# A change to a kernel

A Trainium2 kernel in raw Bass. Each change is traced through the code before it is run; then its result is given, and at the end why.

## The inputs

From the reference program:

~~~python
kernel_name = 'mk_xattn_ffn_d1_seqx_r8_822f3d'
~~~

The reference program's inputs, by name, type and shape:

~~~text
x: float32 [16, 128, 256]
ctx_2048: float32 [16, 128, 256]
L0_xattn_ssm_kernel: float32 [16, 256]
L0_xattn_D: float32 [16]
L0_ffn_w_gate: float32 [256, 8]
L0_ffn_W1: float32 [8, 256, 128]
L0_ffn_b1: float32 [8, 128]
L0_ffn_W2: float32 [8, 128, 256]
L0_ffn_b2: float32 [8, 256]
~~~

## The kernel

This version passes the check below.

~~~python
from contextlib import ExitStack
import concourse.bass as bass
from concourse import mybir
B, HD, L = 16, 128, 256
H, DH = 16, 8
E, I = 8, 128
P = 128
GB = 4
G = B // GB
NC = L // P
CB = NC * GB
TOK = GB * P
ND = DH // 2 + 1
NPAIR = ND * DH
W = DH + ND - 1
HS = 2
STEPS = H // HS
HALF = H // 2
RING = 4
ZW = 72
EPS = 1e-5
EULER = 2.718281828459045
def block_kernel(nc, x, k_src, toep_src, d_src, wgate, w1, b1t, w2, b2, out):
    F32 = mybir.dt.float32
    F32R = mybir.dt.float32r
    ALU = mybir.AluOpType
    ACT = mybir.ActivationFunctionType
    AX = mybir.AxisListType.X
    ctx = ExitStack()
    with ctx:
        def sb(name, shape, dt=F32):
            return ctx.enter_context(nc.sbuf_tensor(name, shape, dt))
        def pb(name):
            return ctx.enter_context(nc.psum_tensor(name, [P, 512], F32))
        def sem(name):
            return ctx.enter_context(nc.semaphore(name))
        toep = sb("toep", [P, H, L])
        w1h = sb("w1h", [P, NC, E, I], F32R)
        w1l = sb("w1l", [P, NC, E, I], F32R)
        w2h = sb("w2h", [P, E, L], F32R)
        w2l = sb("w2l", [P, E, L], F32R)
        wg_sb = sb("wg_sb", [P, NC, E])
        wgh = sb("wgh", [P, NC, E], F32R)
        wgl = sb("wgl", [P, NC, E], F32R)
        b1_sb = sb("b1_sb", [P, E])
        b2_sb = sb("b2_sb", [2 * E, L])
        b2h = sb("b2h", [2 * E, L], F32R)
        b2l = sb("b2l", [2 * E, L], F32R)
        d_sb = sb("d_sb", [P, H])
        ident = sb("ident", [P, P])
        ones = sb("ones", [P, P])
        rank_sb = sb("rank_sb", [P, GB, E])
        half = sb("half", [P, GB])
        euler = sb("euler", [P, GB])
        pick = sb("pick", [2 * E, E, P])
        pickr = sb("pickr", [2 * E, E, P], F32R)
        x_sb = sb("x_sb", [P, B, L])
        xn = sb("xn", [P, GB, L])
        kx = sb("kx", [P, H, NC, GB, W])
        qx = sb("qx", [P, H, NC, GB, W])
        kv = sb("kv", [P, RING, HS, CB * NPAIR])
        z = sb("z", [P, RING, HS, CB, ZW])
        o_sb = sb("o_sb", [P, CB, HD])
        st1 = sb("st1", [P, GB, 6])
        mo1 = sb("mo1", [P, 7, GB])
        rs1 = sb("rs1", [P, GB])
        sh1 = sb("sh1", [P, GB])
        st2 = sb("st2", [P, GB, 6])
        mo2 = sb("mo2", [P, 7, GB])
        rs2 = sb("rs2", [P, GB])
        sh2 = sb("sh2", [P, GB])
        xn2 = sb("xn2", [P, GB, L])
        xh = sb("xh", [P, NC, TOK], F32R)
        xl = sb("xl", [P, NC, TOK], F32R)
        lT = sb("lT", [E, TOK])
        lmax = sb("lmax", [P, GB])
        lsub = sb("lsub", [P, GB, E])
        lexp = sb("lexp", [P, GB, E])
        lsum = sb("lsum", [P, GB])
        lrec = sb("lrec", [P, GB])
        rest = sb("rest", [P, GB, E])
        second = sb("second", [P, GB])
        exp2 = sb("exp2", [P, GB])
        raw2 = sb("raw2", [P, GB])
        eq = sb("eq", [P, GB, E])
        eqr = sb("eqr", [P, GB, E])
        first = sb("first", [P, GB])
        tdif = sb("tdif", [P, GB])
        texp = sb("texp", [P, GB])
        tden = sb("tden", [P, GB])
        tw = sb("tw", [P, GB, 2])
        oh1 = sb("oh1", [P, GB, E])
        oh2 = sb("oh2", [P, GB, E])
        oh1w = sb("oh1w", [P, GB, E])
        oh2w = sb("oh2w", [P, GB, E])
        comb = sb("comb", [P, GB, E])
        combh = sb("combh", [P, GB, E], F32R)
        comb2 = sb("comb2", [P, GB, 2 * E])
        cT = sb("cT", [2 * E, TOK], F32R)
        hg = sb("hg", [P, RING, TOK])
        hw = sb("hw", [P, RING, TOK])
        hh = sb("hh", [P, E, TOK], F32R)
        hl = sb("hl", [P, E, TOK], F32R)
        diag = hg[:].rearrange("p r (q l) -> p (r q) l", l=P)
        w1_raw = hw[:].rearrange("p r (e i) -> p (r e) i", i=I).rearrange("p (c e) i -> p c e i", c=NC)
        w2_raw = hg[:].rearrange("p r (e l) -> p (r e) l", l=L)
        y_ps = [pb(f"y_ps{i}") for i in range(2)]
        m1_ps = [pb(f"m1_ps{i}") for i in range(2)]
        ob_ps = [pb(f"ob_ps{i}") for i in range(2)]
        tr_ps = [pb(f"tr_ps{i}") for i in range(2)]
        down_ps = m1_ps + ob_ps
        last_ps = y_ps + tr_ps
        x0_in = sem("x0_in")
        x_in = sem("x_in")
        kx_in = [sem(f"kx_in{i}") for i in range(2)]
        toep_in = [sem(f"toep_in{i}") for i in range(4)]
        d_in = sem("d_in")
        w_in = sem("w_in")
        stored = sem("stored")
        fill_ok = sem("fill_ok")
        consts = sem("consts")
        diag_ok = sem("diag_ok")
        toep_ok = sem("toep_ok")
        high_ok = sem("high_ok")
        low_ok = sem("low_ok")
        pick_ok = sem("pick_ok")
        moments1 = sem("moments1")
        rstd1 = sem("rstd1")
        shift1 = sem("shift1")
        xn_ok = sem("xn_ok")
        xnT_ps = sem("xnT_ps")
        qx_ok = [sem(f"qx_ok{i}") for i in range(2)]
        kv_ok = sem("kv_ok")
        y_ok = sem("y_ok")
        z_ok = sem("z_ok")
        fold1 = sem("fold1")
        fold2 = sem("fold2")
        fold3 = sem("fold3")
        o_ok = sem("o_ok")
        oT_ps = sem("oT_ps")
        x2_ok = sem("x2_ok")
        moments2 = sem("moments2")
        rstd2 = sem("rstd2")
        shift2 = sem("shift2")
        xn2_ok = sem("xn2_ok")
        x2T_ps = sem("x2T_ps")
        xh_ok = sem("xh_ok")
        xl_ok = sem("xl_ok")
        lT_ps = sem("lT_ps")
        lT_ok = sem("lT_ok")
        logit_ps = sem("logit_ps")
        route = sem("route")
        lexp_ok = sem("lexp_ok")
        exp2_ok = sem("exp2_ok")
        texp_ok = sem("texp_ok")
        cT_ps = sem("cT_ps")
        cT_ok = sem("cT_ok")
        m1_ok = sem("m1_ok")
        gelu_ok = sem("gelu_ok")
        cb_ok = sem("cb_ok")
        hw_ok = sem("hw_ok")
        hh_ok = sem("hh_ok")
        hl_ok = sem("hl_ok")
        hl2_ok = sem("hl2_ok")
        m2_ok = sem("m2_ok")
        out_ok = sem("out_ok")
        MOMENTS = 5
        PARTS = 4
        LOW_POOL = 5
        ROUTE_MAX, ROUTE_SECOND, ROUTE_PAIR = 2, 8, 16
        ROUTE = 25
        def after(eng, s, value):
            if not isinstance(value, int) or value > 0:
                eng.wait_ge(s, value)
        def batches(g, first, n):
            return bass.ds(g * GB + first, n)
        toep_rows = H // len(toep_in)
        block = ctx.enter_context(nc.Block())
        @block.sync
        def _(sp):
            def load_k(g, i):
                hs = slice(i * HALF, (i + 1) * HALF)
                src = k_src[bass.ds(g, 1), :, hs].rearrange("g p h n -> p (g h) n")
                sp.dma_start(kx[:, hs].rearrange("p h c b w -> p h (c b w)"), src).then_inc(kx_in[i], 16)
            def next_k(g):
                for i in range(2):
                    sp.wait_ge(kv_ok, g * STEPS + (i + 1) * (STEPS // 2))
                    load_k(g + 1, i)
            def store(n):
                for t in range(GB):
                    sp.wait_ge(out_ok, n * GB + t + 1)
                    sp.dma_start(out[batches(n, t, 1)].rearrange("b p l -> p b l"),
                                 x_sb[:, batches(n, t, 1), :]).then_inc(stored, 16)
            sp.dma_start(d_sb[:], d_src).then_inc(d_in, 16)
            sp.dma_start(x_sb[:, 0:GB, :], x[0:GB].rearrange("b p l -> p b l")).then_inc(x0_in, 16)
            load_k(0, 0)
            for i, s in enumerate(toep_in):
                h0 = i * toep_rows
                sp.dma_start(toep[:, h0:h0 + toep_rows, :], toep_src[:, h0:h0 + toep_rows, :]).then_inc(s, 16)
                if i == 0:
                    load_k(0, 1)
            sp.dma_start(x_sb[:, GB:B, :], x[GB:B].rearrange("b p l -> p b l")).then_inc(x_in, 16)
            for c in range(NC):
                sp.dma_start(w1_raw[:, c], w1[:, c * P:(c + 1) * P].rearrange("e p i -> p e i")).then_inc(w_in, 16)
            sp.wait_ge(toep_ok, len(toep_in))
            sp.dma_start(w2_raw[:], w2.rearrange("e i l -> i e l")).then_inc(w_in, 16)
            sp.dma_start(wg_sb[:], wgate.rearrange("(c p) e -> p c e", p=P)).then_inc(w_in, 16)
            sp.dma_start(b1_sb[:], b1t).then_inc(w_in, 16)
            sp.dma_start(b2_sb[0:E, :], b2).then_inc(w_in, 16)
            sp.dma_start(b2_sb[E:2 * E, :], b2).then_inc(w_in, 16)
            next_k(0)
            with nc.sync.Fori(1, G - 1) as g:
                next_k(g)
                store(g - 1)
            store(G - 2)
            store(G - 1)
            sp.wait_ge(stored, 16 * B)
        WEIGHTS = 7 * 16
        @block.tensor
        def _(pe):
            def product(o, parts, start, stop):
                (ah, al), (bh, bl) = parts
                nc.tensor.matmul(o, ah, bh, start=start, stop=False)
                nc.tensor.matmul(o, ah, bl, start=False, stop=False)
                return nc.tensor.matmul(o, al, bh, start=False, stop=stop)
            def inputs_T(n):
                after(pe, lT_ok, n - 1)
                after(pe, cT_ok, n - 1)
                pe.wait_ge(xn_ok, (n + 1) * GB)
                for c in range(NC):
                    for b in range(GB):
                        t = nc.tensor.transpose(tr_ps[c][:, b * P:(b + 1) * P],
                                                xn[:, b, c * P:(c + 1) * P], ident[:])
                    t.then_inc(xnT_ps, 1)
            def convolve(g, s, first=False):
                pe.wait_ge(kv_ok, g * STEPS + s + 1)
                for hh in range(HS):
                    h = s * HS + hh
                    if first and h % toep_rows == 0:
                        pe.wait_ge(toep_ok, h // toep_rows + 1)
                    after(pe, z_ok, g * H + h - 1)
                    yp, k = y_ps[h % 2], kv[:, s % RING, hh, :]
                    n = GB * NPAIR
                    nc.tensor.matmul(yp[:, 0:2 * n], toep[:, h, 0:P], k, start=True, stop=False)
                    nc.tensor.matmul(yp[:, n:2 * n], toep[:, h, P:2 * P], k[:, 0:n],
                                     start=False, stop=True).then_inc(y_ok, 1)
            def up(n, e):
                if e >= 2:
                    pe.wait_ge(gelu_ok, n * E + e - 1)
                else:
                    after(pe, out_ok, (n - 1) * GB + e + 1)
                for c in range(NC):
                    t = product(m1_ps[e % 2][:], ((w1h[:, c, e, :], w1l[:, c, e, :]), (xh[:, c, :], xl[:, c, :])),
                                c == 0, c == NC - 1)
                t.then_inc(m1_ok, 1)
            def combine_T(n):
                pe.wait_ge(route, (n + 1) * ROUTE)
                for t in range(GB):
                    last = nc.tensor.transpose(tr_ps[1][0:2 * E, t * P:(t + 1) * P], comb2[:, t, :], ident[:])
                last.then_inc(cT_ps, 1)
            def spread(n, e):
                if e == 0:
                    pe.wait_ge(cT_ok, n + 1)
                if e >= 2:
                    pe.wait_ge(hw_ok, n * E + e - 1)
                else:
                    after(pe, out_ok, n * GB + e - 1)
                nc.tensor.matmul(ob_ps[e % 2][:], pickr[:, e, :], cT[:], start=True, stop=True).then_inc(cb_ok, 1)
            def outputs(n, t, experts, last=False):
                if experts[0] == 0:
                    if last:
                        if t == 0:
                            pe.wait_ge(z_ok, (n + 1) * H)
                    elif t < 2:
                        pe.wait_ge(gelu_ok, n * E + 7 + t)
                    else:
                        pe.wait_ge(hw_ok, n * E + 5 + t)
                o = (last_ps if last else down_ps)[t][:, 0:L]
                tok = slice(t * P, (t + 1) * P)
                for e in experts:
                    if t == 0 and e < LOW_POOL:
                        pe.wait_ge(hl_ok, n * LOW_POOL + e + 1)
                    elif t == 0:
                        pe.wait_ge(hl2_ok, n * (E - LOW_POOL) + e - LOW_POOL + 1)
                    product(o, ((hh[:, e, tok], hl[:, e, tok]), (w2h[:, e, :], w2l[:, e, :])), e == 0, False)
                if experts[-1] == E - 1:
                    nc.tensor.matmul(o, cT[:, tok], b2h[:], start=False, stop=False)
                    nc.tensor.matmul(o, cT[:, tok], b2l[:], start=False, stop=True).then_inc(m2_ok, 1)
            def down(n, experts, last=False):
                for t in range(GB):
                    outputs(n, t, experts, last)
            def attention_T(g, nxt):
                pe.wait_ge(o_ok, (g + 1) * STEPS)
                for p in range(2):
                    if p == 0 and nxt:
                        pe.wait_ge(qx_ok[1], (g + 2) * NC)
                    for bb in range(2):
                        for c in range(NC):
                            t = nc.tensor.transpose(tr_ps[p][:, bb * L + c * P:bb * L + (c + 1) * P],
                                                    o_sb[:, c * GB + 2 * p + bb, :], ident[:])
                    t.then_inc(oT_ps, 1)
            def normed_T(g):
                pe.wait_ge(xn2_ok, (g + 1) * GB)
                for c in range(NC):
                    for b in range(GB):
                        t = nc.tensor.transpose(tr_ps[c][:, b * P:(b + 1) * P],
                                                xn2[:, b, c * P:(c + 1) * P], ident[:])
                    t.then_inc(x2T_ps, 1)
            def logits_T(g):
                pe.wait_ge(xl_ok, (g + 1) * NC)
                for c in range(NC):
                    m = product(tr_ps[0][0:E, :], ((wgh[:, c, :], wgl[:, c, :]), (xh[:, c, :], xl[:, c, :])),
                                c == 0, c == NC - 1)
                m.then_inc(lT_ps, 1)
            def logits(g):
                pe.wait_ge(lT_ok, g + 1)
                for t in range(GB):
                    m = nc.tensor.matmul(tr_ps[1][:, t * E:(t + 1) * E], lT[:, t * P:(t + 1) * P], ident[0:E, 0:E],
                                         start=True, stop=True)
                m.then_inc(logit_ps, 1)
            def iteration(t, prev, tail, nxt):
                n = t - 1
                if prev:
                    up(n, 3)
                    spread(n, 2)
                if tail:
                    convolve(t, 6, not prev)
                if prev:
                    up(n, 4)
                    spread(n, 3)
                    up(n, 5)
                if tail:
                    convolve(t, 7, not prev)
                if prev:
                    spread(n, 4)
                    up(n, 6)
                    spread(n, 5)
                    up(n, 7)
                if tail and nxt:
                    inputs_T(t + 1)
                if nxt:
                    convolve(t + 1, 0, not tail)
                    if not tail:
                        inputs_T(t + 1)
                if tail:
                    attention_T(t, nxt)
                if prev:
                    spread(n, 6)
                    spread(n, 7)
                if nxt:
                    convolve(t + 1, 1, not tail)
                if prev:
                    down(n, range(LOW_POOL))
                if tail:
                    normed_T(t)
                if prev:
                    outputs(n, 0, range(LOW_POOL, E))
                    outputs(n, 1, range(LOW_POOL, E))
                if tail:
                    if not prev:
                        pe.wait_ge(high_ok, PARTS)
                        pe.wait_ge(low_ok, 1)
                    logits_T(t)
                if nxt:
                    convolve(t + 1, 2, not tail)
                if prev:
                    outputs(n, 2, range(LOW_POOL, E))
                if tail:
                    logits(t)
                if prev:
                    outputs(n, 3, range(LOW_POOL, E))
                if nxt:
                    convolve(t + 1, 3, not tail)
                if tail:
                    if not prev:
                        pe.wait_ge(low_ok, PARTS)
                        pe.wait_ge(pick_ok, 1)
                    up(t, 0)
                    up(t, 1)
                    combine_T(t)
                    up(t, 2)
                    spread(t, 0)
                if nxt:
                    convolve(t + 1, 4, not tail)
                if tail:
                    spread(t, 1)
                if nxt:
                    convolve(t + 1, 5, not tail)
            def last_group(n):
                up(n, 3)
                spread(n, 2)
                for e in range(4, E):
                    up(n, e)
                    spread(n, e - 1)
                    down(n, range(e - 4, e - 3), True)
                spread(n, E - 1)
                down(n, range(E - 4, E), True)
            pe.wait_ge(consts, 1)
            iteration(-1, False, False, True)
            iteration(0, False, True, True)
            with nc.tensor.Fori(1, G - 1) as t:
                iteration(t, True, True, True)
            iteration(G - 1, True, True, False)
            last_group(G - 1)
        @block.scalar
        def _(act):
            def inputs(n, i):
                after(act, z_ok, (n - 1) * H + (i + 1) * HALF)
                hs = slice(i * HALF, (i + 1) * HALF)
                for c in range(NC):
                    act.wait_ge(xnT_ps, n * NC + c + 1)
                    src = tr_ps[c][:].rearrange("p (b h i) -> p b h i", b=GB, h=H)[:, :, hs, :]
                    d = qx[:, hs, c, :, :].rearrange("p h b w -> p b h w")
                    nc.scalar.copy(d[:, :, :, 0:DH], src)
                    nc.scalar.copy(d[:, :, :, DH:W], src[:, :, :, 0:W - DH]).then_inc(qx_ok[i], 1)
            def norm(g, dst, rs, sh, shift, done):
                act.wait_ge(shift, g + 1)
                for b in range(GB):
                    nc.scalar.activation(dst[:, b, :], x_sb[:, batches(g, b, 1), :].rearrange("p b l -> p (b l)"),
                                         ACT.Identity, bias=sh[:, b:b + 1], scale=rs[:, b:b + 1]).then_inc(done, 1)
            def norm1(n):
                after(act, xnT_ps, n * NC)
                norm(n, xn, rs1, sh1, shift1, xn_ok)
            def normed(g):
                after(act, x2T_ps, g * NC)
                norm(g, xn2, rs2, sh2, shift2, xn2_ok)
                after(act, m1_ok, g * E)
                for c in range(NC):
                    act.wait_ge(x2T_ps, g * NC + c + 1)
                    nc.scalar.copy(xh[:, c, :], tr_ps[c][:]).then_inc(xh_ok, 1)
                act.wait_ge(lT_ps, g + 1)
                nc.scalar.copy(lT[:], tr_ps[0][0:E, :]).then_inc(lT_ok, 1)
            def gelu(n, e):
                act.wait_ge(m1_ok, n * E + e + 1)
                if e >= RING:
                    act.wait_ge(hw_ok, n * E + e - RING + 1)
                nc.scalar.activation(hg[:, e % RING, :], m1_ps[e % 2][:], ACT.Gelu,
                                     bias=b1_sb[:, e:e + 1], scale=1.0).then_inc(gelu_ok, 1)
            def high(n, e):
                act.wait_ge(hw_ok, n * E + e + 1)
                nc.scalar.copy(hh[:, e, :], hw[:, e % RING, :]).then_inc(hh_ok, 1)
            def combine(n):
                act.wait_ge(cT_ps, n + 1)
                nc.scalar.copy(cT[:], tr_ps[1][0:2 * E, :]).then_inc(cT_ok, 1)
            def router(n):
                act.wait_ge(route, n * ROUTE + 2)
                nc.scalar.activation(lexp[:], lsub[:], ACT.Exp).then_inc(lexp_ok, 1)
            def iteration(t, prev, tail, nxt):
                n = t - 1
                if prev:
                    gelu(n, 4)
                    gelu(n, 5)
                    high(n, 2)
                if nxt:
                    norm1(t + 1)
                if prev:
                    high(n, 3)
                if nxt:
                    inputs(t + 1, 0)
                if prev:
                    gelu(n, 6)
                    gelu(n, 7)
                if nxt:
                    inputs(t + 1, 1)
                if prev:
                    for e in range(4, E):
                        high(n, e)
                if tail:
                    normed(t)
                    router(t)
                    if not prev:
                        act.wait_ge(low_ok, PARTS)
                    gelu(t, 0)
                    gelu(t, 1)
                    combine(t)
                    gelu(t, 2)
                    high(t, 0)
                    gelu(t, 3)
                    high(t, 1)
            norm1(0)
            inputs(0, 0)
            inputs(0, 1)
            act.wait_ge(w_in, WEIGHTS)
            for dst, src in ((wgh, wg_sb[:]), (w1h, w1_raw), (w2h, w2_raw), (b2h, b2_sb[:])):
                nc.scalar.copy(dst[:], src).then_inc(high_ok, 1)
            iteration(0, False, True, True)
            with nc.scalar.Fori(1, G - 1) as t:
                iteration(t, True, True, True)
            iteration(G - 1, True, True, False)
            for e in range(4, E):
                gelu(G - 1, e)
                high(G - 1, e - 2)
            high(G - 1, E - 2)
            high(G - 1, E - 1)
        @block.vector
        def _(dve):
            def norm(g, st, mo, moments):
                k = [0]
                def step(ins):
                    k[0] += 1
                    ins.then_inc(moments, 1)
                    if k[0] < MOMENTS:
                        dve.wait_ge(moments, g * MOMENTS + k[0])
                for b in range(GB):
                    last = nc.vector.bn_stats(st[:, b, :], x_sb[:, batches(g, b, 1), :].rearrange("p b l -> p (b l)"))
                step(last)
                nc.vector.tensor_tensor(mo[:, 0], st[:, :, 1], st[:, :, 4], ALU.add)
                nc.vector.tensor_tensor(mo[:, 1], st[:, :, 1], st[:, :, 4], ALU.subtract)
                step(nc.vector.tensor_tensor(mo[:, 2], st[:, :, 2], st[:, :, 5], ALU.add))
                nc.vector.tensor_scalar(mo[:, 3], mo[:, 0], -0.5, None, ALU.mult)
                step(nc.vector.scalar_tensor_tensor(mo[:, 4], mo[:, 1], L / 4, mo[:, 1], ALU.mult, ALU.mult))
                step(nc.vector.tensor_tensor(mo[:, 5], mo[:, 4], mo[:, 2], ALU.add))
                step(nc.vector.tensor_scalar(mo[:, 6], mo[:, 5], 1 / L, EPS, ALU.mult, ALU.add))
                assert k[0] == MOMENTS
            def norm1(n):
                norm(n, st1, mo1, moments1)
            def norm2(g):
                norm(g, st2, mo2, moments2)
            def times_q(g, h):
                s, hh_ = h // HS, h % HS
                if h % HALF == 0:
                    dve.wait_ge(qx_ok[h // HALF], (g + 1) * NC)
                if hh_ == 0:
                    after(dve, o_ok, g * STEPS + s - RING + 1)
                dve.wait_ge(y_ok, g * H + h + 1)
                yv = y_ps[h % 2][:, 0:CB * NPAIR].rearrange("p (c d i) -> p c d i", c=CB, d=ND)
                q = qx[:, h, :, :, :].rearrange("p c b w -> p (c b) w")
                q_far = bass.AP(tensor=q.tensor, offset=q.offset, ap=[*q.ap[:2], [1, ND], [1, DH]])
                rows = z[:, s % RING, hh_, :, :]
                nc.vector.tensor_tensor(rows[:, :, 0:NPAIR].rearrange("p c (d i) -> p c d i", d=ND),
                                        yv, q_far, ALU.mult)
                q_near = bass.AP(tensor=q.tensor, offset=q.offset, ap=[*q.ap[:2], [0, ND - 2], [1, DH]])
                lo = NPAIR + 1
                mirror = rows[:, :, lo:lo + (ND - 2) * (DH + 1)].rearrange(
                    "p c (d i) -> p c d i", d=ND - 2)[:, :, :, 0:DH]
                nc.vector.tensor_tensor(mirror, yv[:, :, 1:ND - 1, :], q_near, ALU.mult).then_inc(z_ok, 1)
            def fold(g, s, k):
                if k == 0:
                    dve.wait_ge(z_ok, g * H + (s + 1) * HS)
                else:
                    dve.wait_ge(fold1, g * STEPS + s + 1)
                n = 32 >> k
                zz = z[:, s % RING].rearrange("p h c w -> p (h c) w")
                nc.vector.tensor_tensor(zz[:, :, 0:n], zz[:, :, 0:n], zz[:, :, n:2 * n],
                                        ALU.add).then_inc((fold1, fold2)[k], 1)
            def attend(g, s):
                for k in range(HS):
                    times_q(g, s * HS + k)
                    if s:
                        fold(g, s - 1, k)
            def attend_rest(g):
                for k in range(2):
                    fold(g, STEPS - 1, k)
            def residual(g):
                for p in range(2):
                    dve.wait_ge(oT_ps, g * 2 + p + 1)
                    xs = x_sb[:, batches(g, 2 * p, 2), :]
                    nc.vector.tensor_tensor(xs, xs, tr_ps[p][:].rearrange("p (b l) -> p b l", b=2),
                                            ALU.add).then_inc(x2_ok, 1)
            def stepper(n, done):
                k = [done]
                def step(ins, wait=True):
                    k[0] += 1
                    ins.then_inc(route, 1)
                    if wait:
                        dve.wait_ge(route, n * ROUTE + k[0])
                    return k[0]
                return step
            def wide(ap):
                return bass.AP(tensor=ap.tensor, offset=ap.offset, ap=[*ap.ap[:2], [0, E]])
            def router_max(n):
                step = stepper(n, 0)
                lg = tr_ps[1][:, 0:GB * E].rearrange("p (t e) -> p t e", t=GB)
                dve.wait_ge(logit_ps, n + 1)
                step(nc.vector.reduce_max(lmax[:], lg, AX))
                done = step(nc.vector.tensor_tensor(lsub[:], lg, wide(lmax[:]), ALU.subtract), wait=False)
                assert done == ROUTE_MAX
            def router_top(n):
                step = stepper(n, ROUTE_MAX)
                def first_of(found, oh):
                    step(nc.vector.tensor_tensor(eqr[:], found, rank_sb[:], ALU.mult))
                    step(nc.vector.reduce_max(first[:], eqr[:], AX))
                    step(nc.vector.tensor_tensor(oh, rank_sb[:], wide(first[:]), ALU.is_equal))
                dve.wait_ge(route, n * ROUTE + ROUTE_MAX)
                step(nc.vector.tensor_scalar(eq[:], lsub[:], 0.0, None, ALU.is_equal))
                first_of(eq[:], oh1[:])
                step(nc.vector.scalar_tensor_tensor(rest[:], oh1[:], -3e38, lsub[:], ALU.mult, ALU.add))
                done = step(nc.vector.reduce_max(second[:], rest[:], AX))
                assert done == ROUTE_SECOND
                step(nc.vector.tensor_tensor(eq[:], rest[:], wide(second[:]), ALU.is_equal))
                first_of(eq[:], oh2[:])
                dve.wait_ge(lexp_ok, n + 1)
                step(nc.vector.reduce_sum(lsum[:], lexp[:], AX))
                step(nc.vector.reciprocal(lrec[:], lsum[:]))
                dve.wait_ge(exp2_ok, n + 1)
                step(nc.vector.tensor_tensor(raw2[:], exp2[:], lrec[:], ALU.mult))
                done = step(nc.vector.tensor_tensor(tdif[:], raw2[:], lrec[:], ALU.subtract), wait=False)
                assert done == ROUTE_PAIR
            def router_combine(n):
                step = stepper(n, ROUTE_PAIR)
                dve.wait_ge(texp_ok, n + 1)
                step(nc.vector.tensor_scalar(tden[:], texp[:], 1.0, None, ALU.add))
                step(nc.vector.reciprocal(tw[:, :, 0], tden[:]))
                step(nc.vector.tensor_tensor(tw[:, :, 1], texp[:], tw[:, :, 0], ALU.mult))
                step(nc.vector.tensor_tensor(oh1w[:], oh1[:], wide(tw[:, :, 0]), ALU.mult), wait=False)
                step(nc.vector.tensor_tensor(oh2w[:], oh2[:], wide(tw[:, :, 1]), ALU.mult))
                step(nc.vector.tensor_tensor(comb[:], oh1w[:], oh2w[:], ALU.add))
                step(nc.vector.tensor_copy(combh[:], comb[:]))
                step(nc.vector.tensor_copy(comb2[:, :, 0:E], combh[:].bitcast(F32)), wait=False)
                done = step(nc.vector.tensor_tensor(comb2[:, :, E:2 * E], comb[:], combh[:].bitcast(F32),
                                                    ALU.subtract), wait=False)
                assert done == ROUTE
            def weigh(n, e):
                dve.wait_ge(gelu_ok, n * E + e + 1)
                dve.wait_ge(cb_ok, n * E + e + 1)
                if e >= RING:
                    dve.wait_ge(hh_ok, n * E + e - RING + 1)
                    dve.wait_ge(hl_ok, n * LOW_POOL + e - RING + 1)
                nc.vector.tensor_tensor(hw[:, e % RING, :], hg[:, e % RING, :], ob_ps[e % 2][:],
                                        ALU.mult).then_inc(hw_ok, 1)
            def low(n, e):
                dve.wait_ge(hh_ok, n * E + e + 1)
                nc.vector.tensor_tensor(hl[:, e, :], hw[:, e % RING, :], hh[:, e, :].bitcast(F32),
                                        ALU.subtract).then_inc(hl2_ok, 1)
            def weight_low(i):
                part, full, high = ((wgl, wg_sb[:], wgh), (w1l, w1_raw, w1h), (w2l, w2_raw, w2h),
                                    (b2l, b2_sb[:], b2h))[i]
                dve.wait_ge(high_ok, i + 1)
                nc.vector.tensor_tensor(part[:], full, high[:].bitcast(F32), ALU.subtract).then_inc(low_ok, 1)
            def lows(g):
                for c in range(NC):
                    dve.wait_ge(xh_ok, g * NC + c + 1)
                    nc.vector.tensor_tensor(xl[:, c, :], tr_ps[c][:], xh[:, c, :].bitcast(F32),
                                            ALU.subtract).then_inc(xl_ok, 1)
            def finish(n, t, last=False):
                dve.wait_ge(m2_ok, n * GB + t + 1)
                xs = x_sb[:, batches(n, t, 1), :].rearrange("p b l -> p (b l)")
                nc.vector.tensor_tensor(xs, xs, (last_ps if last else down_ps)[t][:, 0:L], ALU.add).then_inc(out_ok, 1)
            def iteration(t, prev, tail, nxt):
                n = t - 1
                if tail:
                    if nxt:
                        norm1(t + 1)
                    attend(t, 6)
                if prev:
                    weigh(n, 2)
                    weigh(n, 3)
                if tail:
                    attend(t, 7)
                    attend_rest(t)
                if prev:
                    weigh(n, 4)
                    weigh(n, 5)
                if nxt:
                    attend(t + 1, 0)
                if tail:
                    residual(t)
                    dve.wait_ge(x2_ok, (t + 1) * 2)
                if prev:
                    weigh(n, 6)
                if tail:
                    norm2(t)
                if prev:
                    weigh(n, 7)
                if nxt:
                    attend(t + 1, 1)
                if prev:
                    for e in range(LOW_POOL, E):
                        low(n, e)
                elif tail:
                    weight_low(0)
                    weight_low(1)
                if tail:
                    lows(t)
                    if not prev:
                        weight_low(2)
                        weight_low(3)
                if nxt:
                    attend(t + 1, 2)
                if prev:
                    finish(n, 0)
                if tail:
                    router_max(t)
                    router_top(t)
                if prev:
                    finish(n, 1)
                    finish(n, 2)
                if tail:
                    router_combine(t)
                if prev:
                    finish(n, 3)
                if nxt:
                    attend(t + 1, 3)
                if tail:
                    weigh(t, 0)
                if nxt:
                    attend(t + 1, 4)
                if tail:
                    weigh(t, 1)
                if nxt:
                    attend(t + 1, 5)
            nc.vector.memset(z[:, :, :, :, NPAIR:ZW], 0.0)
            dve.wait_ge(x0_in, 16)
            norm1(0)
            for i, s in enumerate(toep_in):
                dve.wait_ge(diag_ok, i + 1)
                dve.wait_ge(s, 16)
                hs = slice(i * toep_rows, (i + 1) * toep_rows)
                nc.vector.tensor_tensor(toep[:, hs, 0:P], toep[:, hs, 0:P], diag[:, hs], ALU.add).then_inc(toep_ok, 1)
            iteration(-1, False, False, True)
            dve.wait_ge(consts, 2)
            nc.vector.tensor_copy(pickr[:], pick[:]).then_inc(pick_ok, 1)
            dve.wait_ge(x_in, 16)
            iteration(0, False, True, True)
            with nc.vector.Fori(1, G - 1) as t:
                iteration(t, True, True, True)
            iteration(G - 1, True, True, False)
            for e in range(2, E):
                weigh(G - 1, e)
            for e in range(LOW_POOL, E):
                low(G - 1, e)
            for t in range(GB):
                finish(G - 1, t, True)
        @block.gpsimd
        def _(pool):
            def rstd(g, mo, rs, sh, moments, rstd_, shift):
                pool.wait_ge(moments, (g + 1) * MOMENTS)
                nc.gpsimd.tensor_tensor(rs[:], mo[:, 6], half[:], ALU.pow).then_inc(rstd_, 1)
                pool.wait_ge(rstd_, g + 1)
                nc.gpsimd.tensor_tensor(sh[:], mo[:, 3], rs[:], ALU.mult).then_inc(shift, 1)
            def rstd_1(n):
                rstd(n, mo1, rs1, sh1, moments1, rstd1, shift1)
            def rstd_2(g):
                rstd(g, mo2, rs2, sh2, moments2, rstd2, shift2)
            def pairs(g, s):
                if s % (STEPS // 2) == 0:
                    pool.wait_ge(kx_in[s * HS // HALF], (g + 1) * 16)
                after(pool, y_ok, g * H + (s - RING + 1) * HS)
                k = kx[:, s * HS:(s + 1) * HS].rearrange("p h c b w -> p (h c b) w")
                near = bass.AP(tensor=k.tensor, offset=k.offset, ap=[*k.ap[:2], [0, ND], [1, DH]])
                far = bass.AP(tensor=k.tensor, offset=k.offset, ap=[*k.ap[:2], [1, ND], [1, DH]])
                dst = kv[:, s % RING].rearrange("p h (c d i) -> p (h c) d i", d=ND, i=DH)
                nc.gpsimd.tensor_tensor(dst, near, far, ALU.mult).then_inc(kv_ok, 1)
            def folds(g, s):
                zz = z[:, s % RING].rearrange("p h c w -> p (h c) w")
                n = g * STEPS + s + 1
                pool.wait_ge(fold2, n)
                nc.gpsimd.tensor_tensor(zz[:, :, 0:8], zz[:, :, 0:8], zz[:, :, 8:16], ALU.add).then_inc(fold3, 1)
                pool.wait_ge(fold3, n)
                if s == 0:
                    after(pool, oT_ps, g * 2)
                dst = o_sb[:, :, s * HS * DH:(s + 1) * HS * DH].rearrange("p c (h j) -> p h c j", h=HS)
                zh = z[:, s % RING]
                nc.gpsimd.tensor_tensor(dst, zh[:, :, :, 0:8], zh[:, :, :, 64:72], ALU.add).then_inc(o_ok, 1)
            def low(n, e):
                pool.wait_ge(hh_ok, n * E + e + 1)
                nc.gpsimd.tensor_tensor(hl[:, e, :], hw[:, e % RING, :], hh[:, e, :].bitcast(F32),
                                        ALU.subtract).then_inc(hl_ok, 1)
            def second_exp(n):
                pool.wait_ge(route, n * ROUTE + ROUTE_SECOND)
                nc.gpsimd.tensor_tensor(exp2[:], euler[:], second[:], ALU.pow).then_inc(exp2_ok, 1)
            def pair_exp(n):
                pool.wait_ge(route, n * ROUTE + ROUTE_PAIR)
                nc.gpsimd.tensor_tensor(texp[:], euler[:], tdif[:], ALU.pow).then_inc(texp_ok, 1)
            def iteration(t, prev, tail, nxt):
                n = t - 1
                if tail and nxt:
                    rstd_1(t + 1)
                    pairs(t + 1, 0)
                if prev:
                    low(n, 0)
                    low(n, 1)
                if tail:
                    folds(t, 5)
                if prev:
                    low(n, 2)
                if tail:
                    folds(t, 6)
                    folds(t, 7)
                    if nxt:
                        pairs(t + 1, 1)
                if prev:
                    low(n, 3)
                    low(n, 4)
                if nxt:
                    pairs(t + 1, 2)
                if tail:
                    rstd_2(t)
                if nxt:
                    pairs(t + 1, 3)
                    folds(t + 1, 0)
                    pairs(t + 1, 4)
                    folds(t + 1, 1)
                if tail:
                    second_exp(t)
                    pair_exp(t)
                if nxt:
                    pairs(t + 1, 5)
                    folds(t + 1, 2)
                    pairs(t + 1, 6)
                    folds(t + 1, 3)
                    pairs(t + 1, 7)
                    folds(t + 1, 4)
            nc.gpsimd.memset(half[:], -0.5)
            nc.gpsimd.memset(euler[:], EULER)
            nc.gpsimd.memset(ones[:], 1.0).then_inc(fill_ok, 1)
            pool.wait_ge(fill_ok, 1)
            nc.gpsimd.affine_select(ident[:], ones[:], [[-1, P]], compare_op=ALU.is_equal, fill=0.0,
                                    base=0, channel_multiplier=1).then_inc(consts, 1)
            pool.wait_ge(d_in, 16)
            for i in range(len(toep_in)):
                d_wide = bass.AP(tensor=d_sb, offset=i * toep_rows, ap=[[H, P], [1, toep_rows], [0, P]])
                nc.gpsimd.affine_select(diag[:, i * toep_rows:(i + 1) * toep_rows], d_wide, [[0, toep_rows], [-1, P]],
                                        compare_op=ALU.is_equal, fill=0.0, base=0,
                                        channel_multiplier=1).then_inc(diag_ok, 1)
            pairs(0, 0)
            rstd_1(0)
            pairs(0, 1)
            nc.gpsimd.iota(rank_sb[:], [[0, GB], [-1, E]], base=E, channel_multiplier=0,
                           allow_small_or_imprecise_dtypes=True)
            nc.gpsimd.memset(pick[:], 0.0).then_inc(fill_ok, 1)
            for r in range(2):
                pool.wait_ge(fill_ok, 2 + r)
                nc.gpsimd.affine_select(pick[:], pick[:], [[-1, E], [0, P]], compare_op=ALU.not_equal, fill=1.0,
                                        base=-r * E, channel_multiplier=1).then_inc((fill_ok, consts)[r], 1)
            iteration(-1, False, False, True)
            iteration(0, False, True, True)
            with nc.gpsimd.Fori(1, G - 1) as t:
                iteration(t, True, True, True)
            iteration(G - 1, True, True, False)
            iteration(G, True, False, False)
def kernel(x, ctx_2048, L0_xattn_ssm_kernel, L0_xattn_D, L0_ffn_w_gate, L0_ffn_W1, L0_ffn_b1, L0_ffn_W2, L0_ffn_b2):
    import numpy as np
    import concourse.bacc as bacc
    from concourse.bass_utils import run_bass_kernel_spmd as run
    nc = bacc.Bacc("TRN2", target_bir_lowering=False, num_devices=1)
    ssm = np.asarray(L0_xattn_ssm_kernel)
    k = np.asarray(ctx_2048).reshape(G, GB, H, DH, NC, P).transpose(0, 5, 2, 4, 1, 3)
    ahead = np.concatenate([np.zeros((H, P), ssm.dtype), ssm], axis=1)
    arrays = {
        "x": np.asarray(x),
        "k": np.concatenate([k, k[..., :W - DH]], axis=-1).reshape(G, P, H, CB * W),
        "ssm": np.stack([ahead[:, P - m:P - m + L] for m in range(P)]),
        "d": np.broadcast_to(np.asarray(L0_xattn_D)[None, :], (P, H)),
        "w_gate": np.asarray(L0_ffn_w_gate),
        "w1": np.asarray(L0_ffn_W1),
        "b1t": np.asarray(L0_ffn_b1).T,
        "w2": np.asarray(L0_ffn_W2),
        "b2": np.asarray(L0_ffn_b2),
    }
    arrays = {name: np.ascontiguousarray(a) for name, a in arrays.items()}
    args = [nc.dram_tensor(name, a.shape, mybir.dt.from_np(a.dtype), kind="ExternalInput").ap()
            for name, a in arrays.items()]
    out = nc.dram_tensor("out", (B, HD, L), mybir.dt.float32, kind="ExternalOutput").ap()
    block_kernel(nc, *args, out)
    r = run(nc, [arrays], core_ids=[0])
    return r.results[0]["out"]
~~~

## The check

Each version is built for the chip and then run in the instruction-level simulator with its race detector on. The run must end, and the outputs must be finite and agree with the reference within bounds. A version can fail by a data race, a semaphore race, a deadlock, NaN or inf, wrong values, a read of memory that it has not written, or a refusal by the build. The simulator fills memory that was never written with NaN and refuses most reads of bytes that still belong to an earlier tile.

## Change 1, to the kernel above

~~~diff
--- before.py
+++ after.py
@@ -111,6 +111,7 @@
         down_ps = m1_ps + ob_ps
         last_ps = y_ps + tr_ps
         x0_in = sem("x0_in")
+        x1_in = sem("x1_in")
         x_in = sem("x_in")
         kx_in = [sem(f"kx_in{i}") for i in range(2)]
         toep_in = [sem(f"toep_in{i}") for i in range(4)]
@@ -123,6 +124,7 @@
         toep_ok = sem("toep_ok")
         high_ok = sem("high_ok")
         low_ok = sem("low_ok")
+        w1l_ok = sem("w1l_ok")
         pick_ok = sem("pick_ok")
         moments1 = sem("moments1")
         rstd1 = sem("rstd1")
@@ -191,15 +193,17 @@
                     sp.wait_ge(out_ok, n * GB + t + 1)
                     sp.dma_start(out[batches(n, t, 1)].rearrange("b p l -> p b l"),
                                  x_sb[:, batches(n, t, 1), :]).then_inc(stored, 16)
+            sp.dma_start(x_sb[:, 0:GB, :], x[0:GB].rearrange("b p l -> p b l")).then_inc(x0_in, 16)
             sp.dma_start(d_sb[:], d_src).then_inc(d_in, 16)
-            sp.dma_start(x_sb[:, 0:GB, :], x[0:GB].rearrange("b p l -> p b l")).then_inc(x0_in, 16)
             load_k(0, 0)
             for i, s in enumerate(toep_in):
                 h0 = i * toep_rows
                 sp.dma_start(toep[:, h0:h0 + toep_rows, :], toep_src[:, h0:h0 + toep_rows, :]).then_inc(s, 16)
                 if i == 0:
                     load_k(0, 1)
-            sp.dma_start(x_sb[:, GB:B, :], x[GB:B].rearrange("b p l -> p b l")).then_inc(x_in, 16)
+                if i == 1:
+                    sp.dma_start(x_sb[:, GB:2 * GB, :], x[GB:2 * GB].rearrange("b p l -> p b l")).then_inc(x1_in, 16)
+            sp.dma_start(x_sb[:, 2 * GB:B, :], x[2 * GB:B].rearrange("b p l -> p b l")).then_inc(x_in, 16)
             for c in range(NC):
                 sp.dma_start(w1_raw[:, c], w1[:, c * P:(c + 1) * P].rearrange("e p i -> p e i")).then_inc(w_in, 16)
             sp.wait_ge(toep_ok, len(toep_in))
@@ -226,12 +230,13 @@
             def inputs_T(n):
                 after(pe, lT_ok, n - 1)
                 after(pe, cT_ok, n - 1)
-                pe.wait_ge(xn_ok, (n + 1) * GB)
-                for c in range(NC):
-                    for b in range(GB):
+                for b in range(GB):
+                    pe.wait_ge(xn_ok, n * GB + b + 1)
+                    for c in range(NC):
                         t = nc.tensor.transpose(tr_ps[c][:, b * P:(b + 1) * P],
                                                 xn[:, b, c * P:(c + 1) * P], ident[:])
-                    t.then_inc(xnT_ps, 1)
+                        if b == GB - 1:
+                            t.then_inc(xnT_ps, 1)
             def convolve(g, s, first=False):
                 pe.wait_ge(kv_ok, g * STEPS + s + 1)
                 for hh in range(HS):
@@ -300,12 +305,13 @@
                                                     o_sb[:, c * GB + 2 * p + bb, :], ident[:])
                     t.then_inc(oT_ps, 1)
             def normed_T(g):
-                pe.wait_ge(xn2_ok, (g + 1) * GB)
-                for c in range(NC):
-                    for b in range(GB):
+                for b in range(GB):
+                    pe.wait_ge(xn2_ok, g * GB + b + 1)
+                    for c in range(NC):
                         t = nc.tensor.transpose(tr_ps[c][:, b * P:(b + 1) * P],
                                                 xn2[:, b, c * P:(c + 1) * P], ident[:])
-                    t.then_inc(x2T_ps, 1)
+                        if b == GB - 1:
+                            t.then_inc(x2T_ps, 1)
             def logits_T(g):
                 pe.wait_ge(xl_ok, (g + 1) * NC)
                 for c in range(NC):
@@ -361,11 +367,13 @@
                         pe.wait_ge(high_ok, PARTS)
                         pe.wait_ge(low_ok, 1)
                     logits_T(t)
+                    if not prev:
+                        logits(t)
                 if nxt:
                     convolve(t + 1, 2, not tail)
                 if prev:
                     outputs(n, 2, range(LOW_POOL, E))
-                if tail:
+                if tail and prev:
                     logits(t)
                 if prev:
                     outputs(n, 3, range(LOW_POOL, E))
@@ -373,7 +381,8 @@
                     convolve(t + 1, 3, not tail)
                 if tail:
                     if not prev:
-                        pe.wait_ge(low_ok, PARTS)
+                        pe.wait_ge(low_ok, PARTS - 1)
+                        pe.wait_ge(w1l_ok, 1)
                         pe.wait_ge(pick_ok, 1)
                     up(t, 0)
                     up(t, 1)
@@ -451,9 +460,8 @@
                     gelu(n, 4)
                     gelu(n, 5)
                     high(n, 2)
-                if nxt:
-                    norm1(t + 1)
-                if prev:
+                    if nxt:
+                        norm1(t + 1)
                     high(n, 3)
                 if nxt:
                     inputs(t + 1, 0)
@@ -469,7 +477,7 @@
                     normed(t)
                     router(t)
                     if not prev:
-                        act.wait_ge(low_ok, PARTS)
+                        act.wait_ge(low_ok, PARTS - 1)
                     gelu(t, 0)
                     gelu(t, 1)
                     combine(t)
@@ -480,6 +488,7 @@
             norm1(0)
             inputs(0, 0)
             inputs(0, 1)
+            norm1(1)
             act.wait_ge(w_in, WEIGHTS)
             for dst, src in ((wgh, wg_sb[:]), (w1h, w1_raw), (w2h, w2_raw), (b2h, b2_sb[:])):
                 nc.scalar.copy(dst[:], src).then_inc(high_ok, 1)
@@ -613,6 +622,8 @@
             def weigh(n, e):
                 dve.wait_ge(gelu_ok, n * E + e + 1)
                 dve.wait_ge(cb_ok, n * E + e + 1)
+                if e == 0 and isinstance(n, int) and n == 0:
+                    dve.wait_ge(w1l_ok, 1)
                 if e >= RING:
                     dve.wait_ge(hh_ok, n * E + e - RING + 1)
                     dve.wait_ge(hl_ok, n * LOW_POOL + e - RING + 1)
@@ -622,11 +633,9 @@
                 dve.wait_ge(hh_ok, n * E + e + 1)
                 nc.vector.tensor_tensor(hl[:, e, :], hw[:, e % RING, :], hh[:, e, :].bitcast(F32),
                                         ALU.subtract).then_inc(hl2_ok, 1)
-            def weight_low(i):
-                part, full, high = ((wgl, wg_sb[:], wgh), (w1l, w1_raw, w1h), (w2l, w2_raw, w2h),
-                                    (b2l, b2_sb[:], b2h))[i]
-                dve.wait_ge(high_ok, i + 1)
-                nc.vector.tensor_tensor(part[:], full, high[:].bitcast(F32), ALU.subtract).then_inc(low_ok, 1)
+            def weight_low(part, full, high, highs):
+                dve.wait_ge(high_ok, highs)
+                nc.vector.tensor_tensor(part, full, high[:].bitcast(F32), ALU.subtract).then_inc(low_ok, 1)
             def lows(g):
                 for c in range(NC):
                     dve.wait_ge(xh_ok, g * NC + c + 1)
@@ -639,7 +648,7 @@
             def iteration(t, prev, tail, nxt):
                 n = t - 1
                 if tail:
-                    if nxt:
+                    if prev and nxt:
                         norm1(t + 1)
                     attend(t, 6)
                 if prev:
@@ -668,18 +677,21 @@
                     for e in range(LOW_POOL, E):
                         low(n, e)
                 elif tail:
-                    weight_low(0)
-                    weight_low(1)
+                    weight_low(wgl[:], wg_sb[:], wgh, 1)
                 if tail:
                     lows(t)
                     if not prev:
-                        weight_low(2)
-                        weight_low(3)
+                        weight_low(w2l[:], w2_raw, w2h, 3)
+                        weight_low(b2l[:], b2_sb[:], b2h, 4)
+                        dve.wait_ge(consts, 2)
+                        nc.vector.tensor_copy(pickr[:], pick[:]).then_inc(pick_ok, 1)
+                        router_max(t)
+                        router_top(t)
                 if nxt:
                     attend(t + 1, 2)
                 if prev:
                     finish(n, 0)
-                if tail:
+                if tail and prev:
                     router_max(t)
                     router_top(t)
                 if prev:
@@ -707,11 +719,12 @@
                 dve.wait_ge(s, 16)
                 hs = slice(i * toep_rows, (i + 1) * toep_rows)
                 nc.vector.tensor_tensor(toep[:, hs, 0:P], toep[:, hs, 0:P], diag[:, hs], ALU.add).then_inc(toep_ok, 1)
+            dve.wait_ge(x1_in, 16)
+            dve.wait_ge(shift1, 1)
+            norm1(1)
             iteration(-1, False, False, True)
-            dve.wait_ge(consts, 2)
-            nc.vector.tensor_copy(pickr[:], pick[:]).then_inc(pick_ok, 1)
+            iteration(0, False, True, True)
             dve.wait_ge(x_in, 16)
-            iteration(0, False, True, True)
             with nc.vector.Fori(1, G - 1) as t:
                 iteration(t, True, True, True)
             iteration(G - 1, True, True, False)
@@ -765,7 +778,8 @@
             def iteration(t, prev, tail, nxt):
                 n = t - 1
                 if tail and nxt:
-                    rstd_1(t + 1)
+                    if prev:
+                        rstd_1(t + 1)
                     pairs(t + 1, 0)
                 if prev:
                     low(n, 0)
@@ -790,8 +804,14 @@
                     pairs(t + 1, 3)
                     folds(t + 1, 0)
                     pairs(t + 1, 4)
+                if tail and not prev:
+                    pool.wait_ge(high_ok, 2)
+                    nc.gpsimd.tensor_tensor(w1l[:], w1_raw, w1h[:].bitcast(F32), ALU.subtract).then_inc(w1l_ok, 1)
+                    second_exp(t)
+                    pair_exp(t)
+                if nxt:
                     folds(t + 1, 1)
-                if tail:
+                if tail and prev:
                     second_exp(t)
                     pair_exp(t)
                 if nxt:
@@ -816,6 +836,8 @@
             pairs(0, 0)
             rstd_1(0)
             pairs(0, 1)
+            pool.wait_ge(xn_ok, GB)
+            rstd_1(1)
             nc.gpsimd.iota(rank_sb[:], [[0, GB], [-1, E]], base=E, channel_multiplier=0,
                            allow_small_or_imprecise_dtypes=True)
             nc.gpsimd.memset(pick[:], 0.0).then_inc(fill_ok, 1)
~~~

### Trace

1. Hunks in order.
- New semaphores `x1_in` and `w1l_ok`.
- SP: the x load for group 0 moves ahead of `d_sb`. Group 1 of `x_sb` gets its own DMA on `x1_in`, and groups 2 and 3 stay on `x_in`.
- PE `inputs_T` and `normed_T`: batch is now the outer loop, with one wait per batch on `xn_ok`/`xn2_ok`; `tr_ps[0..1]` increments come at b=3.
- PE iteration(0): `logits(0)` moves before `convolve(1, 2)`, and the waits become `low_ok` 3 plus `w1l_ok` 1.
- ACT: `norm1(1)` leaves iteration(0) for the prologue, and the `low_ok` wait becomes 3.
- DVE: `weigh(0,0)` waits `w1l_ok`; `weight_low` takes operands and w1l is dropped from it. `norm1(1)` moves to the prologue. `pickr` moves into iteration(0), the router top moves earlier there, and the `x_in` wait moves after iteration(0).
- Pool: `rstd_1(1)` moves to the prologue, w1l is computed here, and `second_exp`/`pair_exp` of group 0 move before `folds(1,1)`.

2. x loads. DMAs write batches 0-3, 4-7 and 8-15, which are disjoint and complete. Does anything touch 8-15 before `dve.wait_ge(x_in, 16)`? Iteration(0) on DVE no longer calls `norm1`, because of `if prev and nxt`; `residual(0)` and `norm2(0)` use batches 0-3. DVE `norm1(1)` waits `x1_in` 16 and reads 4-7. ACT reads 4-7 after `shift1` 2, which follows Pool's `moments1` 10, which follows `x1_in`. Group 2 is first read by `norm1(2)` at t=1, after `x_in`. Closed.

3. Reuse of mo1 and st1 in `norm1(1)`. Pool reads `mo[:, 6]` and `mo[:, 3]` for group 0, and the second read increments `shift1`. DVE has `dve.wait_ge(shift1, 1)` before rewriting. The st1 reads of group 0 were followed by waits on `moments` 2 and 3. Moments values for g=1 are waits 6..9 and a final 10, matching `(g + 1) * MOMENTS` = 10.

4. Reuse of rs1 and sh1. Pool writes them for group 1 after `pool.wait_ge(xn_ok, GB)` = 4, so all four ACT reads of group 0 have completed. For group 2, Pool waits `moments1` 15. DVE `norm1(2)` comes after `attend(1,0)`, which waited `qx_ok[0]` 4, hence `xnT_ps` 4, hence `xn_ok` 8. Is mo1 free for `norm1(2)`? Pool's `rstd_1(1)` comes before `pairs(0,2)`, whose kv feeds y that DVE waits for, and ACT's `norm1(1)` waited `shift1` 2 before the same `xn_ok` 8. Closed.

5. The xn buffer. ACT `norm1(1)` starts with `after(act, xnT_ps, 2)`, so both increments of `inputs_T(0)` are in. PE issues tr_ps[0] b=3 with an increment, then tr_ps[1] b=3 with an increment. The Trainium skill says matmuls complete in program order, so value n*2+1 covers all four transposes into bank 0, and n*2+2 those into bank 1. ACT reading bank 0 meets PE only in bank 1.

6. Could the earlier start of the transposes overwrite a bank still being read? `inputs_T(1)` begins at `xn_ok` 5, from an ACT instruction behind `inputs(0,1)` on a FIFO engine. For later groups the `lT_ok` and `cT_ok` waits remain, and DVE's last read of tr_ps[1] precedes `route` 25, which `combine_T` waited for. `normed_T` begins at `xn2_ok` g*4+1, whose activation waits `shift2`. That needs all of `norm2`, which follows both residual reads (`x2_ok` wait). The `first_mm` clearing of bits between alternating banks harms nothing, since transposes do not accumulate here.

7. w1l on Pool. `pool.wait_ge(high_ok, 2)`: ACT's second copy is w1h, made after `w_in` 112. So w1_raw and w1h are both complete. Operands are SBUF [P,2,8,128], fp32 inputs and an F32R output, the same form as Pool's `low`; no PSUM is used. w1_raw aliases hw: its first overwriter is `weigh(0,0)`, where `n` is the int 0, so the `w1l_ok` wait is emitted. In the Fori, `n` is not an int, but that code comes later. PE reads w1l in `up(0,0)` after `w1l_ok` 1.

8. `low_ok` counts. Increments are wgl=1, w2l=2, b2l=3. `logits_T(0)` waits 1 for wgl. ACT waits 3 before `gelu(0,0)` overwrites hg, which is w2_raw, so w2l has been read out. `outputs` uses w2l and b2l after PE's wait for 3. `weight_low` waits for high 1, 3, 4, matching the ACT order wgh, w1h, w2h, b2h.

9. pickr and rank_sb. `dve.wait_ge(consts, 2)` now precedes `router_top(0)`, the first reader of rank_sb; iota sits before pick's two selects on Pool. Do those selects and the iota share the queue order only? The iota touches rank_sb alone, and later Pool instructions (`kv_ok`, `fold3`, `o_ok`, then `exp2_ok`) also follow. Later work in the same queue stands between it and DVE's use: `pairs(1,1)`'s chain has long followed the iota. PE waits `pick_ok` before spreading.

10. Prologue deadlock? Pool: diag, `pairs(0,0)`, `rstd_1(0)`, `pairs(0,1)`, wait `xn_ok` 4, `rstd_1(1)`. `xn_ok` 4 needs only `shift1` 1. `moments1` 10 needs DVE's toep adds, whose diags Pool issued already, plus `x1_in` and `shift1` 1. ACT: `inputs(0,*)` needs `inputs_T(0)`, behind `convolve(0,0)`, which needs `kv_ok` 1 and `toep_ok` 1. Then `norm1(1)` needs `shift1` 2. No cycle. SP waits only for `toep_ok` 4 before w2.

11. Iteration(0) deadlock? DVE reaches `router_top(0)` before `attend(1,2)` and needs `exp2_ok` 1. Pool before `second_exp(0)`:
- `folds(1,0)` waits `fold2` 9, given in `attend(1,1)`, which DVE has done.
- `pairs(1,4)` waits `y_ok` 18, from `convolve(1,0)`.
- w1l waits `high_ok` 2.
`folds(1,1)`, which needs `attend(1,2)`, now stands after both exponentials. Closed by that move.

12. PE side. `logits(0)` needs `lT_ok` 1: ACT's `normed(0)` needs `lT_ps` 1 from `logits_T(0)`, needing `xl_ok` 2 and `low_ok` 1, all before DVE's router. tr_ps[1] is free for logits since `xl_ok` 2 covers `lows`. Then `convolve(1,2)` waits `z_ok` 19 and 20, from `attend(1,1)`. `convolve(1,3)` waits 21 and 22, from `attend(1,2)`, which waits `o_ok` 7. `up(0,0)` waits `low_ok` 3, `w1l_ok` and `pick_ok`, all given. `combine_T` needs `route` 25 from `router_combine`, whose `texp_ok` follows `route` 16. `attend(1,5)` waits `o_ok` 10 from `folds(1,1)`, then reachable. No cycle.

13. Middle and last trips. At t=1, ACT runs gelu 4, gelu 5, high 2, norm1(2), high 3 as before. DVE and Pool do norm1(2)/rstd_1(2), and logits and exponentials keep their old places. At G-1 no norm1 is issued on any engine. Totals: `moments1` 20, `shift1` 4, `xn_ok` 16, `xnT_ps` 8, unchanged.

14. `w1l_ok` has one incrementing engine, and `x1_in` and `x_in` have one DMA each, so a count of these names one event. No buffer is added. The riskiest new access is Pool reading w1_raw in hw while DVE will overwrite hw; `dve.wait_ge(w1l_ok, 1)` closes it. The rewriting of mo1 and rs1 is closed by the `shift1` and `xn_ok` waits. No fault was found; the forecast is a pass.

Verdict before the run: it passes the check (chance of passing: 91 in 100).

### Result

The version passed the check.

## Why change 1 passed

A near version failed with a data race:

~~~text
RaceCondition: Single-core race (core 0)
WRITE(mo1) without proper synchronization with prior op READ(mo1) which is Pool instruction #16, but this WRITE is only synchronized with Pool instructions through #13.
Prior Instruction I-2560 :  PL TensorTensor wait:S[rstd1]>=1 out=[dt.float32@sh1_set:[[4, 128], [1, 4]]] in=[dt.float32@mo1_set+12:[[28, 128], [1, 4]], dt.float32@rs1_set:[[4, 128], [1, 4]]] op=AluOpType.mult  update:S[shift1]++1
[cut]
~~~

From that version to this one:

~~~diff
--- before.py
+++ after.py
@@ -721,4 +721,5 @@
                 nc.vector.tensor_tensor(toep[:, hs, 0:P], toep[:, hs, 0:P], diag[:, hs], ALU.add).then_inc(toep_ok, 1)
             dve.wait_ge(x1_in, 16)
+            dve.wait_ge(shift1, 1)
             norm1(1)
             iteration(-1, False, False, True)
@@ -804,9 +805,12 @@
                     folds(t + 1, 0)
                     pairs(t + 1, 4)
+                if tail and not prev:
+                    pool.wait_ge(high_ok, 2)
+                    nc.gpsimd.tensor_tensor(w1l[:], w1_raw, w1h[:].bitcast(F32), ALU.subtract).then_inc(w1l_ok, 1)
+                    second_exp(t)
+                    pair_exp(t)
+                if nxt:
                     folds(t + 1, 1)
-                if tail:
-                    if not prev:
-                        pool.wait_ge(high_ok, 2)
-                        nc.gpsimd.tensor_tensor(w1l[:], w1_raw, w1h[:].bitcast(F32), ALU.subtract).then_inc(w1l_ok, 1)
+                if tail and prev:
                     second_exp(t)
                     pair_exp(t)
~~~

The easiest place to break is the reuse of `mo1` when `norm1(1)` moves into DVE's prologue. Pool's `rstd` for group 0 reads `mo[:, 6]`, then `mo[:, 3]`, and the second read increments `shift1`. DVE rewrites those rows for group 1. The added `dve.wait_ge(shift1, 1)` puts both reads before the rewrite.

The near version lacks that line. Its message names the unprotected read: the Pool TensorTensor I-2560, with input `mo1_set+12` (3 rows of 4, so `mo[:, 3]`) and update `shift1`. DVE was synchronized with Pool only through #13, while the read is #16. The overwriting instruction is not named; likely it is the `tensor_scalar` into `mo[:, 3]`. The message decides the case. In the kernel before the change, `norm1(1)` stood in iteration(0), after `attend(0, s)` waits on `y_ok`; that y needs `kv_ok` from Pool work issued behind `rstd_1(0)`.

The other hunk removes a cycle (not run). In the near version `folds(1, 1)` waits `fold2` 10 before `second_exp(0)`. That value comes from `attend(1, 2)`, which DVE reaches only after `router_top(0)` has waited `exp2_ok` 1. The passing order puts both exponentials first.

Reuse of `rs1` and `sh1` is held by `pool.wait_ge(xn_ok, GB)`, and `w1_raw` in `hw` by `dve.wait_ge(w1l_ok, 1)`.

On a chip. No chip run of this version is shown, and a pass in the simulator leaves that open.

The trace in hindsight. The forecast was right. Step 3 decided it, naming the wait whose absence the near version's message shows; step 11 found the exponential order that avoids the cycle. 

Two closings are brief. Step 6 rests on "behind `inputs(0,1)` on a FIFO engine": the waited `xn_ok` 5 comes from a later ACT compute instruction, so the earlier ACT reads of `tr_ps` are complete. A second line is `convolve(0, 7)`: it waits `z_ok` 13 and 14, and `times_q(0, 8)` had already waited `qx_ok[1]` 2, so the ACT reads of `tr_ps` are complete.

Step 9 names the direct line, `dve.wait_ge(consts, 2)`, met by a select issued after the iota, but then rests on Pool queue order and points vaguely at a later chain. The pass settles both only for the simulator.

To carry over. When one group's statistics step is hoisted into a prologue, check that a semaphore incremented by the other engine's last read of the shared scratch, or by a later compute instruction of that engine, is waited on, directly or through other engines' waits, before the rewrite. When waits are reordered around it, check that no fold waits on work queued behind the result it delays.
